# A change to a kernel

A Trainium2 kernel in Tile for eight cores. Each change is traced through the code before it is run; then its result is given, and at the end why.

## The inputs

From the reference program:

~~~python
kernel_name = 'mk_vit_tower_postln_d1_tok_img256_r4_409163'
~~~

The reference program's inputs, by name, type and shape, before any split over the cores:

~~~text
x: bfloat16 [8, 64, 128, 64]
L0_tok_W: bfloat16 [64, 1152]
L0_ffn_router_w: bfloat16 [8, 64]
L0_ffn_w1: bfloat16 [8, 64, 64]
L0_ffn_b1: bfloat16 [8, 64]
L0_ffn_w2: bfloat16 [8, 64, 64]
L0_ffn_b2: bfloat16 [8, 64]
~~~

## The kernel

This version passes the check below.

~~~python
import math
import numpy as np
import concourse.bass as bass
from concourse import mybir
F32 = mybir.dt.float32
BF = mybir.dt.bfloat16
AF = mybir.ActivationFunctionType
OP = mybir.AluOpType
AX = mybir.AxisListType
ALL = [list(range(8))]
C = 64
NT = 8
E = 8
OW = 65
VW = 66
NORM_FLOOR = 1e-24
LN_EPS = 1e-5
LN_SHIFT = 24
SYM = (1, 2, 3)
def input_shard_spec():
    return {"x": (("core_a", "core_b", "hbm"), None, None, None)}
def bc(ap, n):
    k = len(ap.shape)
    return ap.unsqueeze(k).to_broadcast([*ap.shape, n])
def dft_rows():
    import ml_dtypes
    p, f = np.arange(16), np.arange(9)
    ang = 2 * np.pi * np.outer(f, p) / 16
    d = np.concatenate([np.cos(ang), -np.sin(ang)]) / 4.0
    hi = d.astype(ml_dtypes.bfloat16)
    lo = (d - hi.astype(np.float64)).astype(ml_dtypes.bfloat16)
    rows = np.zeros((4, 32, 2, 16), ml_dtypes.bfloat16)
    rows[:, :18, 0], rows[:, :18, 1] = hi, lo
    return rows.reshape(128, 32)
def kernel(tc, ins, outs):
    nc = tc.nc
    x, W = ins["x"], ins["L0_tok_W"]
    rw, w1, b1, w2, b2 = (ins["L0_ffn_" + k] for k in ("router_w", "w1", "b1", "w2", "b2"))
    out = outs[0]
    dft = nc.inline_tensor(dft_rows(), name="dft_rows")
    pid = nc.partition_id()
    with (
        tc.tile_pool(name="const", bufs=1) as cp,
        tc.tile_pool(name="work", bufs=1) as wp,
        tc.tile_pool(name="e", bufs=4) as ep,
        tc.tile_pool(name="pss", bufs=2, space=bass.MemoryType.PSUM) as pss,
        tc.tile_pool(name="pso", bufs=1, space=bass.MemoryType.PSUM) as pso,
    ):
        nc.scalar.preload_act_table_set("natural_log_exp_and_others")
        wr = cp.tile([128, 16, C], BF, name="wr")
        wv = W[:, :].rearrange("(g d) (r c) -> g r d c", g=4, c=C)
        dsb = cp.tile([128, 2, 16], BF, name="dsb")
        nc.gpsimd.dma_start(out=dsb[:].rearrange("p a b -> p (a b)"), in_=dft[:, :])
        for g in range(4):
            eng = nc.sync if g % 2 == 0 else nc.scalar
            eng.dma_start(out=wr[32 * g : 32 * g + 18], in_=wv[g])
        xt = wp.tile([128, 72, C], BF, name="xt")
        for a, b in ((0, 24), (24, 48), (48, 72)):
            bb = min(b, 64)
            nc.sync.dma_start(out=xt[0:64, a:b, :], in_=x[0, :, a:b, :])
            nc.scalar.dma_start(out=xt[64:128, a:bb, :], in_=x[0, :, 64 + a : 64 + bb, :])
        w1d = cp.tile([128, E, C], BF, name="w1d")
        w1v = w1[:, :, :].rearrange("e d h -> d e h")
        w2p = cp.tile([128, 4, C], BF, name="w2p")
        b2s = cp.tile([8, C], BF, name="b2s")
        b1r = cp.tile([4, 128], BF, name="b1r")
        rwr = cp.tile([8, 2, C], BF, name="rwr")
        warm = cp.tile([128, 512], BF, name="warm")
        nc.vector.memset(warm[:], 0.0)
        shift = cp.tile([128, 1], F32, name="shift")
        nc.vector.memset(shift[:], 0.5 * LN_SHIFT * math.log(2.0))
        vm = wp.tile([128, NT, VW], BF, name="vm")
        nc.vector.memset(vm[:, :, C : C + 1], 5.0)
        idt = cp.tile([128, 128], BF, name="idt")
        nc.gpsimd.memset(idt[:], 0.0)
        nc.gpsimd.affine_select(
            out=idt[:], in_=idt[:], compare_op=OP.not_equal, fill=1.0, base=0, pattern=[[-1, 128]], channel_multiplier=1
        )
        send = wp.tile([128, 8, NT * OW], BF, name="send")
        nc.gpsimd.memset(send[:], 0.0)
        def rsqrt(dst, src):
            nc.scalar.activation(dst, src, AF.Ln, scale=float(2**LN_SHIFT))
            nc.scalar.activation(dst, dst, AF.Exp, scale=-0.5, bias=shift[:])
        wps = pso.tile([128, 512], F32, name="wps", tag="y1")
        for i in range(8):
            nc.tensor.matmul(wps[:], lhsT=warm[:, 0:128], rhs=warm[:], start=True, stop=True)
        weff = cp.tile([128, 16, C], BF, name="weff")
        psw = [pss.tile([128, 2, 512], F32, name="psw", tag="s") for _ in range(2)]
        for d in range(16):
            for part in range(2):
                for g in range(4):
                    rows = slice(32 * g, 32 * g + 18)
                    nc.tensor.matmul(
                        psw[g // 2][0:64, g % 2, d * 16 : d * 16 + 16],
                        lhsT=wr[rows, d, :],
                        rhs=dsb[rows, part, :],
                        start=(part == 0),
                        stop=(part == 1),
                    )
        for g2 in range(2):
            src = psw[g2][0:64, :, 0:256].rearrange("c g (d p) -> c p g d", p=16)
            for hf in range(2):
                dst = weff[64 * hf : 64 * hf + 64, :, 32 * g2 : 32 * g2 + 32].rearrange("c p (g d) -> c p g d", g=2)
                if hf == 0 and g2 == 0:
                    nc.vector.tensor_copy(dst, src)
                else:
                    nc.scalar.copy(dst, src)
        for _ in range(4):
            nc.tensor.matmul(wps[:], lhsT=warm[:, 0:128], rhs=warm[:], start=True, stop=True)
        xq = wp.tile([128, 8, 9, C], BF, name="xq")
        for m0, m1 in ((0, 3), (3, 6), (6, 9)):
            if m1 == 9:
                nc.vector.tensor_copy(xt[64:128, 64:72, :], xt[64:128, 63:64, :].to_broadcast([64, 8, C]))
            nc.vector.tensor_copy(
                xq[:, :, m0:m1, :], xt[:, 8 * m0 : 8 * m1, :].rearrange("c (m q) v -> c q m v", q=8)
            )
        h = wp.tile([128, NT, C], F32, name="h")
        f = wp.tile([128, NT, C], F32, name="f")
        ss = wp.tile([128, NT], F32, name="ss")
        rn = wp.tile([128, NT], F32, name="rn")
        mx = wp.tile([128, NT], F32, name="mx")
        negm = wp.tile([128, NT], F32, name="negm")
        em = wp.tile([128, NT], F32, name="em")
        sq = wp.tile([128, NT, C], F32, name="sq")
        vp = wp.tile([128, NT, OW], BF, name="vp")
        ftd = wp.tile([128, NT, 128], BF, name="ftd")
        mine = wp.tile([128, 4, 128], BF, name="mine")
        def ks(ap, hf):
            return ap.rearrange("p (a k) d -> p a k d", a=2)[:, :, 2 * hf : 2 * hf + 2]
        def ks2(ap, hf):
            return ap.rearrange("p (a k) -> p a k", a=2)[:, :, 2 * hf : 2 * hf + 2]
        def half_tiles(ap, hf):
            return ap.rearrange("p (a k) d -> p a k d", a=2)[:, :, 2 * hf : 2 * hf + 2]
        for hf in range(2):
            psh = pss.tile([128, 2, 8, C], F32, name="psh", tag="s")
            for kk in range(2):
                for p in range(16):
                    for th in range(2):
                        rows = slice(th * 64, th * 64 + 64)
                        m0 = 2 * (2 * hf + kk) + p // 8
                        nc.tensor.matmul(
                            psh[:, th, kk, :],
                            lhsT=xq[rows, p % 8, m0 : m0 + 2, :].rearrange("c m v -> c (m v)"),
                            rhs=weff[rows, p, :],
                            start=(p == 0),
                            stop=(p == 15),
                        )
            if hf == 1:
                for _ in range(7):
                    nc.tensor.matmul(wps[:], lhsT=warm[:, 0:128], rhs=warm[:], start=True, stop=True)
            hp = psh[:, :, 0:2, :]
            nc.scalar.activation(ks(sq[:], hf), hp, AF.Square)
            nc.vector.reduce_sum(out=ks2(ss[:], hf), in_=ks(sq[:], hf), axis=AX.X)
            nc.vector.tensor_scalar_max(ks2(ss[:], hf), ks2(ss[:], hf), NORM_FLOOR)
            rsqrt(ks2(rn[:], hf), ks2(ss[:], hf))
            nc.vector.tensor_mul(ks(vm[:, :, 0:C], hf), hp, bc(ks2(rn[:], hf), C))
            pst = pso.tile([128, 2, 2, 128], BF, name="pst", tag=("t", "ro")[hf])
            for th in range(2):
                for k in range(2):
                    for u in range(2):
                        nc.tensor.transpose(
                            pst[64 * u : 64 * u + 64, th, k, :], vm[:, 4 * th + 2 * hf + k, 0:C], idt[:]
                        )
            nc.vector.tensor_copy(half_tiles(ftd[:], hf), pst[:])
            nc.vector.tensor_mul(ks2(mx[:], hf), ks2(ss[:], hf), ks2(rn[:], hf))
            nc.vector.scalar_tensor_tensor(
                out=ks2(negm[:], hf), in0=ks2(mx[:], hf), scalar=-1.0, in1=ks2(rn[:], hf), op0=OP.mult, op1=OP.mult
            )
            nc.scalar.copy(ks(h[:], hf), hp)
        nc.vector.tensor_copy(mine[0:64], ftd[0:64, 0:4, :])
        nc.vector.tensor_copy(mine[64:128], ftd[64:128, 4:8, :])
        nc.scalar.activation(em[:], negm[:], AF.Exp, scale=-1.0)
        nc.gpsimd.tensor_copy(vm[:, :, C + 1 : C + 2], negm[:].unsqueeze(2))
        nc.gpsimd.tensor_mul(vp[:], vm[:, :, 0:OW], bc(em[:], OW))
        nc.gpsimd.tensor_mul(f[:], h[:], bc(rn[:], C))
        fall = wp.tile([128, 8, 512], BF, name="fall")
        vall = wp.tile([128, 8, NT * VW], BF, name="vall")
        with tc.collective(replica_groups=ALL, shared_outs=[fall[:], vall[:]], sems=2) as cc:
            cc.remote_dma_broadcast_einops(
                fall[:], mine[:].rearrange("p q t -> p (q t)"), remote_sem=cc.sems[0], repeat="R p f -> S p R f"
            )
            cc.remote_dma_broadcast_einops(
                vall[:], vm[:].rearrange("p t w -> p (t w)"), remote_sem=cc.sems[1], repeat="R p f -> S p R f"
            )
            cc.wait_inc(cc.sems[0], 16, acquire=[fall[:]])
            cc.wait_inc(cc.sems[1], 16, acquire=[vall[:]])
        nc.gpsimd.dma_start(out=w1d[0:64], in_=w1v)
        nc.gpsimd.dma_start(out=w1d[64:128], in_=w1v)
        nc.gpsimd.dma_start(out=w2p[:], in_=w2[:, :, :].rearrange("(k e) h d -> (e h) k d", e=2))
        nc.gpsimd.dma_start(out=b2s[:], in_=b2[:, :])
        nc.gpsimd.dma_start(out=b1r[:], in_=b1[:, :].rearrange("(k e) h -> k (e h)", e=2))
        nc.gpsimd.dma_start(out=rwr[:, 0, :], in_=rw[:, :])
        nc.gpsimd.dma_start(out=rwr[:, 1, :], in_=rw[:, :])
        frel = [wp.tile([128, 4, 128], BF, name=f"frel{d}") for d in SYM]
        vrel = [wp.tile([128, NT, VW], BF, name=f"vrel{d}") for d in (*SYM, 4)]
        f4 = wp.tile([128, NT, 128], BF, name="f4")
        for n, d in enumerate((*SYM, 4)):
            slot = bass.ds((pid + d) % 8, 1)
            if d == 4:
                for up in range(2):
                    for th in range(2):
                        nc.sync.dma_start(
                            out=f4[64 * up : 64 * up + 64, 4 * th : 4 * th + 4, :].rearrange("p q t -> p (q t)"),
                            in_=fall[64 * th : 64 * th + 64, slot, :].rearrange("p r f -> p (r f)"),
                        )
            else:
                nc.sync.dma_start(
                    out=frel[n][:].rearrange("p q t -> p (q t)"), in_=fall[:, slot, :].rearrange("p r f -> p (r f)")
                )
            nc.sync.dma_start(
                out=vrel[n][:].rearrange("p t w -> p (t w)"), in_=vall[:, slot, :].rearrange("p r f -> p (r f)")
            )
        negm4 = wp.tile([128, NT], F32, name="negm4")
        em4 = wp.tile([128, NT], F32, name="em4")
        vp4 = wp.tile([128, NT, OW], BF, name="vp4")
        oacc = wp.tile([128, NT, OW], F32, name="oacc")
        units = []
        for blk, d in enumerate((0, *SYM, 4)):
            for t in range(NT):
                units.append((blk, d, t))
        state = {}
        def qk(n):
            blk, d, t = units[n]
            sc = pss.tile([128, 1024], F32, name="sc", tag="s")
            stat = f4 if d == 4 else ftd
            mov = None if d in (0, 4) else frel[blk - 1]
            for u in range(2):
                rows = slice(64 * u, 64 * u + 64)
                nc.tensor.matmul(
                    sc[:, 512 * u : 512 * u + 512],
                    lhsT=stat[rows, t, :],
                    rhs=(ftd[rows, 4 * u : 4 * u + 4, :] if mov is None else mov[rows]).rearrange("p q t -> p (q t)"),
                    start=True,
                    stop=True,
                )
            e = ep.tile([128, NT, 128], BF, name="e")
            bias = (negm4 if d == 4 else negm)[:, t : t + 1]
            nc.scalar.activation(e[:].rearrange("p c t -> p (c t)"), sc[:], AF.Exp, bias=bias)
            state[n] = [e, None]
        yz = {}
        def columns(n):
            blk, d, t = units[n]
            if t == 0:
                yz[blk] = [pso.tile([128, 4, OW], F32, name=f"y{b}", tag=f"y{b}") for b in range(2)]
            e = state[n][0]
            vals = vp4 if d == 4 else vp
            for c in range(NT):
                b, o = divmod(c, 4)
                nc.tensor.matmul(
                    yz[blk][b][:, o, :],
                    lhsT=e[:, c, :],
                    rhs=vals[:, t, :],
                    start=(t == 0 and o == 0),
                    stop=(t == NT - 1),
                    skip_group_check=True,
                )
        def turn(n):
            e = state[n][0]
            tp = pso.tile([128, NT, 128], BF, name="tp", tag="t")
            for c in range(NT):
                nc.tensor.transpose(tp[:, c, :], e[:, c, :], idt[:])
            et = ep.tile([128, NT, 128], BF, name="et")
            nc.vector.tensor_copy(et[:], tp[:])
            state[n][1] = et
        def rows_(n):
            blk, d, t = units[n]
            et = state[n][1]
            ro = pso.tile([128, OW], F32, name="ro", tag="ro")
            for c in range(NT):
                nc.tensor.matmul(
                    ro[:], lhsT=et[:, c, :], rhs=vrel[blk - 1][:, c, 0:OW], start=(c == 0), stop=(c == NT - 1)
                )
            nc.vector.scalar_tensor_tensor(
                out=oacc[:, t, :], in0=ro[:], scalar=em[:, t : t + 1], in1=oacc[:, t, :], op0=OP.mult, op1=OP.add
            )
        def close(blk, d):
            for b in range(2):
                cols = slice(4 * b, 4 * b + 4)
                if d == 0:
                    nc.vector.tensor_copy(oacc[:, cols, :], yz[blk][b][:])
                elif d == 4:
                    nc.vector.tensor_add(out=oacc[:, cols, :], in0=yz[blk][b][:], in1=oacc[:, cols, :])
                else:
                    dst = send[:, bass.ds((pid + d) % 8, 1), b * 4 * OW : (b + 1) * 4 * OW]
                    nc.vector.tensor_copy(
                        dst.rearrange("p r w -> p (r w)"), yz[blk][b][:].rearrange("p o w -> p (o w)")
                    )
        def process(a, late):
            turn(a)
            if late is not None:
                rows_(late)
            columns(a)
            columns(a + 1)
            if a % 8 == 6:
                close(a // 8, units[a][1])
            turn(a + 1)
            rows_(a)
        got = wp.tile([128, 8, NT * OW], BF, name="got")
        n_sym = 8 * len(SYM)
        with tc.manual_schedule(engines={mybir.EngineType.PE, mybir.EngineType.Activation}):
            qk(0)
            qk(1)
            for n in range(8):
                columns(n)
                qk(n + 2)
            close(0, 0)
            late = None
            for a in range(8, 8 + n_sym, 2):
                if a > 8:
                    qk(a)
                    qk(a + 1)
                    process(a - 2, late)
                    late = a - 1
                if a == 16:
                    nc.vector.tensor_copy(negm4[:], vrel[3][:, :, C + 1])
                    nc.scalar.activation(em4[:], negm4[:], AF.Exp, scale=-1.0)
                    nc.vector.tensor_mul(vp4[:], vrel[3][:, :, 0:OW], bc(em4[:], OW))
            first4 = 8 + n_sym
            qk(first4)
            qk(first4 + 1)
            process(first4 - 2, late)
            rows_(first4 - 1)
            with tc.collective(replica_groups=ALL, shared_outs=[got[:]], sems=1) as cc:
                cc.remote_dma_broadcast_einops(got[:], send[:], remote_sem=cc.sems[0], rearrange="R p S f -> S p R f")
                cc.wait_inc(cc.sems[0], 16, acquire=[got[:]])
            for n in range(first4, len(units)):
                columns(n)
                if n + 2 < len(units):
                    qk(n + 2)
            rsum = wp.tile([128, NT * OW], F32, name="rsum")
            gs = [got[:, bass.ds((pid + 8 - d) % 8, 1), :].rearrange("p r w -> p (r w)") for d in SYM]
            nc.gpsimd.tensor_add(out=rsum[:], in0=gs[0], in1=gs[1])
            nc.gpsimd.tensor_add(out=rsum[:], in0=rsum[:], in1=gs[2])
            nc.vector.tensor_add(out=oacc[:], in0=oacc[:], in1=rsum[:].rearrange("p (t w) -> p t w", w=OW))
            close(4, 4)
        idx2 = cp.tile([128, 8], F32, name="idx2")
        res2 = cp.tile([128, C], BF, name="res2")
        nc.gpsimd.tensor_add(out=res2[:], in0=idt[:, 0:64], in1=idt[:, 64:128])
        nc.gpsimd.tensor_scalar(out=res2[:], in0=res2[:], scalar1=2.0, scalar2=1.0, op0=OP.mult, op1=OP.mult)
        sel = cp.tile([8, E, C], BF, name="sel")
        nc.gpsimd.tensor_copy(sel[:], bc(idt[0:8, 0:8], C))
        pt = pso.tile([128, 1024], BF, name="pt", tag="ro")
        nc.tensor.transpose(pt[:, 0:4], b1r[:], idt[0:4, 0:4])
        nc.tensor.transpose(pt[:, 4:12], rwr[:].rearrange("e r d -> e (r d)"), idt[0:8, 0:8])
        b1t = cp.tile([128, 4], F32, name="b1t")
        nc.vector.tensor_copy(b1t[:], pt[:, 0:4])
        rwt = cp.tile([128, 8], BF, name="rwt")
        nc.vector.tensor_copy(rwt[:], pt[:, 4:12])
        rden = wp.tile([128, NT], F32, name="rden")
        fcm = wp.tile([128, NT, C], F32, name="fcm")
        mean = wp.tile([128, NT], F32, name="mean")
        var = wp.tile([128, NT], F32, name="var")
        cen = wp.tile([128, NT, C], F32, name="cen")
        h1 = wp.tile([128, NT, C], F32, name="h1")
        hl = wp.tile([128, NT, 2, C], BF, name="hl")
        psx = pso.tile([128, NT, 128], BF, name="psx", tag="t")
        def layernorm_stats(src, s):
            nc.vector.reduce_sum(out=mean[:, s], in_=src, axis=AX.X)
            nc.vector.tensor_scalar_mul(mean[:, s], mean[:, s], 1.0 / C)
            nc.vector.tensor_sub(out=cen[:, s], in0=src, in1=bc(mean[:, s], C))
            nc.scalar.activation(sq[:, s], cen[:, s], AF.Square)
            nc.vector.reduce_sum(out=var[:, s], in_=sq[:, s], axis=AX.X)
            nc.vector.tensor_scalar(out=var[:, s], in0=var[:, s], scalar1=1.0 / C, scalar2=LN_EPS, op0=OP.mult, op1=OP.add)
            rsqrt(var[:, s], var[:, s])
        for b in range(2):
            s = slice(4 * b, 4 * b + 4)
            nc.vector.reciprocal(rden[:, s], oacc[:, s, C])
            nc.vector.tensor_mul(fcm[:, s], oacc[:, s, 0:C], bc(rden[:, s], C))
            nc.vector.scalar_tensor_tensor(
                out=fcm[:, s], in0=f[:, s], scalar=0.8, in1=fcm[:, s], op0=OP.mult, op1=OP.add
            )
            nc.scalar.activation(sq[:, s], fcm[:, s], AF.Square)
            nc.vector.reduce_sum(out=ss[:, s], in_=sq[:, s], axis=AX.X)
            nc.vector.tensor_scalar_max(ss[:, s], ss[:, s], NORM_FLOOR)
            rsqrt(rn[:, s], ss[:, s])
            nc.vector.tensor_mul(fcm[:, s], fcm[:, s], bc(rn[:, s], C))
            nc.vector.tensor_add(out=fcm[:, s], in0=fcm[:, s], in1=h[:, s])
            layernorm_stats(fcm[:, s], s)
            nc.vector.tensor_mul(h1[:, s], cen[:, s], bc(var[:, s], C))
            nc.vector.tensor_copy(hl[:, s, 0, :], h1[:, s])
            nc.vector.tensor_sub(out=hl[:, s, 1, :], in0=h1[:, s], in1=hl[:, s, 0, :])
            for t in range(4 * b, 4 * b + 4):
                nc.tensor.transpose(psx[:, t, :], hl[:, t].rearrange("p r d -> p (r d)"), idt[:])
        ht = wp.tile([128, NT * 128], BF, name="ht")
        nc.vector.tensor_copy(
            ht[:].rearrange("p (t a v) -> p t a v", a=2, v=C),
            psx[:].rearrange("p t w -> p (t w)").rearrange("p (a t v) -> p t a v", a=2, v=C),
        )
        psl = pso.tile([128, NT, E], F32, name="psl", tag="ro")
        for t in range(NT):
            nc.tensor.matmul(psl[:, t, :], lhsT=ht[:, t * 128 : t * 128 + 128], rhs=rwt[:], start=True, stop=True)
        lg = wp.tile([128, NT, E], F32, name="lg")
        nc.vector.tensor_copy(lg[:], psl[:])
        top = wp.tile([128, NT, 8], F32, name="top")
        for t in range(NT):
            nc.vector.max(out=top[:, t, :], in_=lg[:, t, :])
        pr = wp.tile([128, NT, E], F32, name="pr")
        den = wp.tile([128, NT, E], F32, name="den")
        nc.vector.tensor_sub(out=pr[:], in0=lg[:], in1=top[:, :, 0:1].to_broadcast([128, NT, E]))
        nc.scalar.activation(pr[:], pr[:], AF.Tanh, scale=0.5)
        keep = wp.tile([128, NT, E], F32, name="keep")
        nc.vector.tensor_tensor(out=keep[:], in0=lg[:], in1=top[:, :, 1:2].to_broadcast([128, NT, E]), op=OP.is_ge)
        nc.vector.tensor_scalar(out=den[:], in0=pr[:], scalar1=-1.0, scalar2=1.0, op0=OP.mult, op1=OP.add)
        nc.vector.reciprocal(den[:], den[:])
        nc.vector.scalar_tensor_tensor(out=pr[:], in0=pr[:], scalar=1.0, in1=den[:], op0=OP.add, op1=OP.mult)
        tot = wp.tile([128, NT], F32, name="tot")
        nc.vector.reduce_sum(out=tot[:], in_=pr[:], axis=AX.X)
        nc.vector.tensor_mul(keep[:], keep[:], pr[:])
        two = wp.tile([128, NT], F32, name="two")
        nc.vector.reduce_sum(out=two[:], in_=keep[:], axis=AX.X)
        nc.vector.scalar_tensor_tensor(out=two[:], in0=tot[:], scalar=1e-12, in1=two[:], op0=OP.mult, op1=OP.max)
        nc.vector.reciprocal(two[:], two[:])
        comb = wp.tile([128, NT, E], BF, name="comb")
        nc.vector.tensor_mul(comb[:], keep[:], bc(two[:], E))
        psc = pso.tile([8, NT, 128], BF, name="psc", tag="t")
        for t in range(NT):
            nc.tensor.transpose(psc[:, t, :], comb[:, t, :], idt[:])
        ct = wp.tile([8, NT * 128], BF, name="ct")
        nc.vector.tensor_copy(ct[:], psc[:].rearrange("p t w -> p (t w)"))
        g = wp.tile([128, 4, 1024], BF, name="g")
        for k in range(4):
            psg = pss.tile([128, 1024], F32, name="psg", tag="s")
            for hf in range(2):
                cols = slice(hf * 512, hf * 512 + 512)
                nc.tensor.matmul(
                    psg[:, cols],
                    lhsT=w1d[:, 2 * k : 2 * k + 2, :].rearrange("d e h -> d (e h)"),
                    rhs=ht[:, cols],
                    start=True,
                    stop=True,
                )
            nc.scalar.activation(g[:, k, :], psg[:], AF.Gelu, bias=b1t[:, k : k + 1])
        g2 = wp.tile([128, 4, 1024], BF, name="g2")
        for hf in range(2):
            cols = slice(hf * 512, hf * 512 + 512)
            for k in range(4):
                psb = pso.tile([128, 512], F32, name="psb", tag=f"y{k % 2}")
                nc.tensor.matmul(
                    psb[:],
                    lhsT=sel[:, 2 * k : 2 * k + 2, :].rearrange("d e h -> d (e h)"),
                    rhs=ct[:, cols],
                    start=True,
                    stop=True,
                )
                nc.vector.tensor_mul(g2[:, k, cols], g[:, k, cols], psb[:])
        zo = wp.tile([128, 2, 4 * C], BF, name="zo")
        full = [wp.tile([128, 8, 4 * C], BF, name=f"full{b}") for b in range(2)]
        ov = out[:, :, :].rearrange("b (v a t) d -> a v b (t d)", v=64, a=2)
        for b in range(2):
            s = slice(4 * b, 4 * b + 4)
            psy = pso.tile([128, 4, C], F32, name="psy", tag=("ro", "t")[b])
            for o in range(4):
                t = 4 * b + o
                cols = slice(t * 128, t * 128 + 128)
                nc.tensor.matmul(psy[:, o, :], lhsT=ht[:, cols], rhs=res2[:], start=True, stop=False)
                nc.tensor.matmul(psy[:, o, :], lhsT=ct[:, cols], rhs=b2s[:], start=False, stop=False)
                for k in range(4):
                    nc.tensor.matmul(psy[:, o, :], lhsT=g2[:, k, cols], rhs=w2p[:, k, :], start=False, stop=(k == 3))
            layernorm_stats(psy[:], s)
            nc.vector.tensor_mul(zo[:, b].rearrange("p (t d) -> p t d", d=C), cen[:, s], bc(var[:, s], C))
        with tc.collective(replica_groups=ALL, shared_outs=[full[0][:], full[1][:]], sems=2) as cc:
            for b in range(2):
                cc.remote_dma_broadcast_einops(full[b][:], zo[:, b], remote_sem=cc.sems[b], repeat="R p f -> S p R f")
            for b in range(2):
                cc.wait_inc(cc.sems[b], 16, acquire=[full[b][:]])
        for b in range(2):
            for a in range(2):
                eng = nc.sync if a == 0 else nc.scalar
                eng.dma_start(
                    out=ov[a][:, :, b * 256 : b * 256 + 256], in_=full[b][a * 64 : a * 64 + 64]
                )
~~~

## The check

Each version is built for the chip and then run in the instruction-level simulator with its race detector on. The run must end, and the outputs must be finite and agree with the reference within bounds. A version can fail by a data race, a semaphore race, a deadlock, NaN or inf, wrong values, a read of memory that it has not written, or a refusal by the build. The simulator fills memory that was never written with NaN and refuses most reads of bytes that still belong to an earlier tile. Tile gives a tile its slot at its first write; tiles of one tag take their slots in the order in which the code first writes them, while other ready work may be reordered; a deadlock over slots is found when the kernel is built.

## Change 1, to the kernel above

~~~diff
--- before.py
+++ after.py
@@ -81,39 +81,6 @@
         def rsqrt(dst, src):
             nc.scalar.activation(dst, src, AF.Ln, scale=float(2**LN_SHIFT))
             nc.scalar.activation(dst, dst, AF.Exp, scale=-0.5, bias=shift[:])
-        wps = pso.tile([128, 512], F32, name="wps", tag="y1")
-        for i in range(8):
-            nc.tensor.matmul(wps[:], lhsT=warm[:, 0:128], rhs=warm[:], start=True, stop=True)
-        weff = cp.tile([128, 16, C], BF, name="weff")
-        psw = [pss.tile([128, 2, 512], F32, name="psw", tag="s") for _ in range(2)]
-        for d in range(16):
-            for part in range(2):
-                for g in range(4):
-                    rows = slice(32 * g, 32 * g + 18)
-                    nc.tensor.matmul(
-                        psw[g // 2][0:64, g % 2, d * 16 : d * 16 + 16],
-                        lhsT=wr[rows, d, :],
-                        rhs=dsb[rows, part, :],
-                        start=(part == 0),
-                        stop=(part == 1),
-                    )
-        for g2 in range(2):
-            src = psw[g2][0:64, :, 0:256].rearrange("c g (d p) -> c p g d", p=16)
-            for hf in range(2):
-                dst = weff[64 * hf : 64 * hf + 64, :, 32 * g2 : 32 * g2 + 32].rearrange("c p (g d) -> c p g d", g=2)
-                if hf == 0 and g2 == 0:
-                    nc.vector.tensor_copy(dst, src)
-                else:
-                    nc.scalar.copy(dst, src)
-        for _ in range(4):
-            nc.tensor.matmul(wps[:], lhsT=warm[:, 0:128], rhs=warm[:], start=True, stop=True)
-        xq = wp.tile([128, 8, 9, C], BF, name="xq")
-        for m0, m1 in ((0, 3), (3, 6), (6, 9)):
-            if m1 == 9:
-                nc.vector.tensor_copy(xt[64:128, 64:72, :], xt[64:128, 63:64, :].to_broadcast([64, 8, C]))
-            nc.vector.tensor_copy(
-                xq[:, :, m0:m1, :], xt[:, 8 * m0 : 8 * m1, :].rearrange("c (m q) v -> c q m v", q=8)
-            )
         h = wp.tile([128, NT, C], F32, name="h")
         f = wp.tile([128, NT, C], F32, name="f")
         ss = wp.tile([128, NT], F32, name="ss")
@@ -125,13 +92,46 @@
         vp = wp.tile([128, NT, OW], BF, name="vp")
         ftd = wp.tile([128, NT, 128], BF, name="ftd")
         mine = wp.tile([128, 4, 128], BF, name="mine")
+        wps = pso.tile([128, 512], F32, name="wps", tag="y1")
         def ks(ap, hf):
             return ap.rearrange("p (a k) d -> p a k d", a=2)[:, :, 2 * hf : 2 * hf + 2]
         def ks2(ap, hf):
             return ap.rearrange("p (a k) -> p a k", a=2)[:, :, 2 * hf : 2 * hf + 2]
-        def half_tiles(ap, hf):
-            return ap.rearrange("p (a k) d -> p a k d", a=2)[:, :, 2 * hf : 2 * hf + 2]
-        for hf in range(2):
+        def keep_warm(n):
+            for _ in range(n):
+                nc.tensor.matmul(wps[:], lhsT=warm[:, 0:128], rhs=warm[:], start=True, stop=True)
+        weff = cp.tile([128, 16, C], BF, name="weff")
+        xq = wp.tile([128, 8, 9, C], BF, name="xq")
+        def fold():
+            psw = [pss.tile([128, 2, 512], F32, name="psw", tag="s") for _ in range(2)]
+            for d in range(16):
+                for part in range(2):
+                    for g in range(4):
+                        rows = slice(32 * g, 32 * g + 18)
+                        nc.tensor.matmul(
+                            psw[g // 2][0:64, g % 2, d * 16 : d * 16 + 16],
+                            lhsT=wr[rows, d, :],
+                            rhs=dsb[rows, part, :],
+                            start=(part == 0),
+                            stop=(part == 1),
+                        )
+            for g2 in range(2):
+                src = psw[g2][0:64, :, 0:256].rearrange("c g (d p) -> c p g d", p=16)
+                for hf in range(2):
+                    dst = weff[64 * hf : 64 * hf + 64, :, 32 * g2 : 32 * g2 + 32].rearrange(
+                        "c p (g d) -> c p g d", g=2
+                    )
+                    if hf == 0 and g2 == 0:
+                        nc.vector.tensor_copy(dst, src)
+                    else:
+                        nc.scalar.copy(dst, src)
+        def regroup(m0, m1):
+            if m1 == 9:
+                nc.vector.tensor_copy(xt[64:128, 64:72, :], xt[64:128, 63:64, :].to_broadcast([64, 8, C]))
+            nc.vector.tensor_copy(
+                xq[:, :, m0:m1, :], xt[:, 8 * m0 : 8 * m1, :].rearrange("c (m q) v -> c q m v", q=8)
+            )
+        def embed(hf):
             psh = pss.tile([128, 2, 8, C], F32, name="psh", tag="s")
             for kk in range(2):
                 for p in range(16):
@@ -145,15 +145,16 @@
                             start=(p == 0),
                             stop=(p == 15),
                         )
-            if hf == 1:
-                for _ in range(7):
-                    nc.tensor.matmul(wps[:], lhsT=warm[:, 0:128], rhs=warm[:], start=True, stop=True)
-            hp = psh[:, :, 0:2, :]
+            return psh[:, :, 0:2, :]
+        def square(hf, hp):
             nc.scalar.activation(ks(sq[:], hf), hp, AF.Square)
             nc.vector.reduce_sum(out=ks2(ss[:], hf), in_=ks(sq[:], hf), axis=AX.X)
             nc.vector.tensor_scalar_max(ks2(ss[:], hf), ks2(ss[:], hf), NORM_FLOOR)
             rsqrt(ks2(rn[:], hf), ks2(ss[:], hf))
+        def normalize(hf, hp):
             nc.vector.tensor_mul(ks(vm[:, :, 0:C], hf), hp, bc(ks2(rn[:], hf), C))
+            nc.scalar.copy(ks(h[:], hf), hp)
+        def flip(hf):
             pst = pso.tile([128, 2, 2, 128], BF, name="pst", tag=("t", "ro")[hf])
             for th in range(2):
                 for k in range(2):
@@ -161,17 +162,37 @@
                         nc.tensor.transpose(
                             pst[64 * u : 64 * u + 64, th, k, :], vm[:, 4 * th + 2 * hf + k, 0:C], idt[:]
                         )
-            nc.vector.tensor_copy(half_tiles(ftd[:], hf), pst[:])
-            nc.vector.tensor_mul(ks2(mx[:], hf), ks2(ss[:], hf), ks2(rn[:], hf))
+            nc.vector.tensor_copy(
+                ftd[:].rearrange("p (a k) d -> p a k d", a=2)[:, :, 2 * hf : 2 * hf + 2], pst[:]
+            )
+        with tc.manual_schedule(
+            engines={mybir.EngineType.PE, mybir.EngineType.Activation, mybir.EngineType.DVE}
+        ):
+            keep_warm(8)
+            fold()
+            regroup(0, 3)
+            keep_warm(4)
+            hp0 = embed(0)
+            regroup(3, 6)
+            square(0, hp0)
+            regroup(6, 9)
+            hp1 = embed(1)
+            normalize(0, hp0)
+            square(1, hp1)
+            flip(0)
+            keep_warm(4)
+            normalize(1, hp1)
+            flip(1)
+            keep_warm(2)
+            nc.vector.tensor_copy(mine[0:64], ftd[0:64, 0:4, :])
+            nc.vector.tensor_copy(mine[64:128], ftd[64:128, 4:8, :])
+            nc.vector.tensor_mul(mx[:], ss[:], rn[:])
             nc.vector.scalar_tensor_tensor(
-                out=ks2(negm[:], hf), in0=ks2(mx[:], hf), scalar=-1.0, in1=ks2(rn[:], hf), op0=OP.mult, op1=OP.mult
-            )
-            nc.scalar.copy(ks(h[:], hf), hp)
-        nc.vector.tensor_copy(mine[0:64], ftd[0:64, 0:4, :])
-        nc.vector.tensor_copy(mine[64:128], ftd[64:128, 4:8, :])
-        nc.scalar.activation(em[:], negm[:], AF.Exp, scale=-1.0)
-        nc.gpsimd.tensor_copy(vm[:, :, C + 1 : C + 2], negm[:].unsqueeze(2))
-        nc.gpsimd.tensor_mul(vp[:], vm[:, :, 0:OW], bc(em[:], OW))
+                out=negm[:], in0=mx[:], scalar=-1.0, in1=rn[:], op0=OP.mult, op1=OP.mult
+            )
+            nc.vector.tensor_copy(vm[:, :, C + 1 : C + 2], negm[:].unsqueeze(2))
+            nc.scalar.activation(em[:], negm[:], AF.Exp, scale=-1.0)
+            nc.vector.tensor_mul(vp[:], vm[:, :, 0:OW], bc(em[:], OW))
         nc.gpsimd.tensor_mul(f[:], h[:], bc(rn[:], C))
         fall = wp.tile([128, 8, 512], BF, name="fall")
         vall = wp.tile([128, 8, NT * VW], BF, name="vall")
~~~

### Trace

1. The hunks in order.
 - Hunk 1 deletes the inline warm-up matmuls on `wps` (pso tag `y1`), the weight fold (`psw`, pss tag `s`, writing `weff`), and the loop that filled `xq` for (0,3), (3,6), (6,9) before any embedding matmul.
 - Hunk 2 allocates `wps`, `weff`, `xq` later, drops `half_tiles`, and defines `keep_warm`, `fold`, `regroup` and `embed`.
 - Hunk 3 makes `embed` return the PSUM view and splits the rest into `square`, `normalize` and `flip`. The copy into `h` moves to `normalize`.
 - Hunk 4 writes `ftd` with an inline rearrange, adds a `tc.manual_schedule` over PE, Activation and DVE with a fixed call order, computes `mx` and `negm` over all eight columns at once, and moves the `vm` column C+1 and `vp` from GpSimd to VectorE.

2. PSUM slots of tag `s` (two slots, 4 KiB each, two banks each). First writes in code order: `psw[0]`, `psw[1]`, `psh` of `embed(0)`, `psh` of `embed(1)`, then `sc` of `qk(0)`. `embed(0)` needs `psw[0]` free; its readers are one VectorE copy and one ScalarE copy, both issued in `fold()`. `embed(1)` needs `psw[1]` free; its readers are two ScalarE copies in `fold()`. `qk(0)` needs the first `psh` free; its readers are the Square, the `tensor_mul` and the `scalar.copy`, all earlier in the manual block. No slot wait points at a later instruction of the same engine. This place has no cycle.

3. Tags of pool `pso`. `wps` holds `y1` from `keep_warm(8)` to `keep_warm(2)`; `columns(0)` then takes `y0` and `y1`. `flip(0)` uses `t`, `flip(1)` uses `ro`. `tp` and `ro` come later, after the `ftd` copies. The order matches, so this closes.

4. ScalarE and VectorE order. ScalarE: three fold copies, Square(0), Ln and Exp(0), `h` copy(0), Square(1), Ln and Exp(1), `h` copy(1), Exp for `em`. VectorE: one fold copy, `regroup(0,3)`, `regroup(3,6)`, sums for half 0, `regroup(6,9)`, normalize(0), sums for half 1, `ftd` half 0, normalize(1), `ftd` half 1, then `mine`, `mx`, `negm`, column C+1, `vp`. Each wait goes to something earlier in the call order, so no cross-engine cycle appears. Same-engine data dependencies on ScalarE and VectorE still get their semaphores from Tile; the manual schedule fixes order only.

5. Moved operands. `vm[:, :, C + 1 : C + 2]` and `vp` on VectorE are SBUF operands, 128 partitions, legal. `vp` reads `vm[:, :, 0:OW]`, whose column C was set to 5.0 and whose columns 0..63 come from both normalize calls. `mx` reads `ss` and `rn`, complete after both squares. The broadcast of `vm` follows all its writers. Closed by the order in the block.

6. `xq` is the moved read most in need of tracing. Writers, from `regroup(m0, m1)`: `xq[:, :, m0:m1, :]`, called as `regroup(0, 3)`, then `regroup(3, 6)`, then `regroup(6, 9)`. Between the first two stand `keep_warm(4)` and `hp0 = embed(0)`. The question is which m indices `embed(0)` reads.

7. The reading lines are `m0 = 2 * (2 * hf + kk) + p // 8` and `lhsT=xq[rows, p % 8, m0 : m0 + 2, :]`. With hf = 0:
 - kk = 0, p = 0..7: m0 = 0, reads m 0 and 1.
 - kk = 0, p = 8..15: m0 = 1, reads m 1 and 2.
 - kk = 1, p = 0..7: m0 = 2, reads m 2 and 3.
 - kk = 1, p = 8..15: m0 = 3, reads m 3 and 4.
 `regroup(0, 3)` has written m = 0, 1, 2 only. The first kk = 1 matmul, p = 0, th = 0, already asks for m = 3.

8. Could something else have written m = 3 and 4? `xq` is a fresh tile of pool `wp`; its only writer is the `tensor_copy` in `regroup`. No memset touches it. In the old text all three copies came before the hf loop, so the deleted loop carried exactly this order.

9. Could Tile delay `embed(0)` until `regroup(3, 6)`? Dependencies follow the order in which instructions are traced: a read traced before a write makes the write wait for the read. `regroup(3, 6)` therefore waits behind the `embed(0)` matmuls that read its bytes, so it lands after them on every schedule. The manual order of PE and DVE does not alter this.

10. What the bytes hold at that time: `xq` has its slot from `regroup(0, 3)`, and its m = 3, 4 bytes were never written by anyone in this kernel, as `wp` gives each name its own slot. The kk = 1 matmuls load them as the stationary operand. The NaN fill would then spread through `psh` columns for k = 1 and `vm`, if the run were let past the read.

11. `embed(1)` for completeness: hf = 1 gives m0 = 4..7, reading m = 4..8, and `regroup(3, 6)` and `regroup(6, 9)` both precede it. The padding of `xt[64:128, 64:72]` precedes the last copy. Only the first half is affected.

12. Weighing: slots, engine order and moved operands close. The read in step 7 is certain on every schedule and early in the run, ahead of any output. Its first form is a matmul reading bytes of `xq` that nothing has written; NaN on the way is its consequence, and the next most likely label. The forecast is a failure by an unwritten read.

Verdict before the run: it reads memory that it has not written, or goes out of bounds (chance of passing: 3 in 100).

### Result

The version read memory that it had not written, or went out of bounds.

~~~text
concourse.bass_interp.WorkerFailure: Worker process crashed during simulation: 1 (exit code 1), 2 (exit code 1), 3 (exit code 1), 4 (exit code 1), 5 (exit code 1), 6 (exit code 1), 7 (exit code 1), 8 (exit code 1)
Worker 1 raised RuntimeError: Attempt to read data for sbuf tensor xq_162 (id: 31) accessed memory that's partially uninitialized
(The other workers' errors are in this exception's `raised`, and on stderr.)
~~~

## Trying a fix

Step 7 found it: the message names `xq_162`, the tile `xq`, whose m = 3 and 4 the kk = 1 matmuls of `embed(0)` read before `regroup(3, 6)` is traced. That copy must precede `embed(0)`; `regroup(6, 9)` already precedes `embed(1)`, which reads m = 4 to 8.

~~~diff
--- before.py
+++ after.py
@@ -173,6 +173,6 @@
             regroup(0, 3)
             keep_warm(4)
+            regroup(3, 6)
             hp0 = embed(0)
-            regroup(3, 6)
             square(0, hp0)
             regroup(6, 9)
~~~

With the swap, m = 0 to 5 are written before `embed(0)` reads m = 0 to 4, and its kk = 1 matmuls now wait for the copy. Tile count and space stay the same. The copy waits only for loads of `xt` rows 24 to 47, issued earlier, so no cycle arises on PE or VectorE. The remaining risk is a later fault in the manual order that the early stop hid; the traced slots and operands show none. Chance of passing: 91 in 100.

The patched version passed the check.

The run confirms that calling `regroup(3, 6)` ahead of `embed(0)` cures the fault and that no second one was hidden behind it; the patched version was not run on a chip. What it gives up is the piecewise placing of that one copy after `embed(0)`. A call between the kk = 0 and kk = 1 matmuls would also serve, so "must precede `embed(0)`" asks for more than the reads need. "The copy waits only for loads" is too narrow: the manual VectorE order also puts it behind the fold copy and `regroup(0, 3)`.

## Why change 1 failed

Tile tracks dependencies through each tile's access history in the order of the code, so a write traced later does not feed an earlier read. Before the change, the loop over all three pieces of `xq` stood ahead of every embedding matmul, and that text order alone protected the reads. A chip would be harmed too, since the same order makes the matmuls consume whatever SBUF held (not run).

The trace in hindsight. The forecast was right, and steps 6 to 8 decided it. Step 4 holds too: every wait does point backwards, since reads that precede their writer wait for no writer. The absence of a cycle does not show that the bytes read were written, which is what steps 6 to 9 check.

Step 11 holds, and the patched version passed with `embed(1)` untouched. Step 10's "never written by anyone in this kernel" is true only up to that read, because `regroup(3, 6)` writes those bytes afterwards. Its NaN spread was conditional; the simulator stopped at the read. The failing run agrees with step 9 that nothing delays `embed(0)` until the write.

To carry over. When a preparation loop is split into pieces interleaved with its consumers, compute the exact index range each consumer call reads, including the index m0 + 1 that a slice such as `m0 : m0 + 2` adds, and compare it with the pieces called before it.
